# A change to a kernel

A Trainium2 kernel in raw Bass. Each change is traced through the code before it is run; then its result is given, and at the end why.

## The inputs

The reference program's inputs, by name, type and shape:

~~~text
L0_attn_x: float32 [4, 512, 128]
L0_attn_W_state: float32 [128, 128]
L0_attn_b_state: float32 [128]
L0_attn_W_gate: float32 [128, 128]
L0_attn_b_gate: float32 [128]
L0_ffn_ln1_w: float32 [128]
L0_ffn_ln1_b: float32 [128]
L0_ffn_in_proj_w: float32 [384, 128]
L0_ffn_in_proj_b: float32 [384]
L0_ffn_out_proj_w: float32 [128, 128]
L0_ffn_out_proj_b: float32 [128]
L0_ffn_ln2_w: float32 [128]
L0_ffn_ln2_b: float32 [128]
L0_ffn_router_w: float32 [8, 128]
L0_ffn_w1: float32 [8, 128, 256]
L0_ffn_w2: float32 [8, 256, 128]
L1_attn_w_qkv: float32 [128, 3072]
L1_attn_b_qkv: float32 [3072]
L1_attn_w_out: float32 [1024, 128]
L1_attn_b_out: float32 [128]
L1_ffn_Wp1: float32 [128, 128]
L1_ffn_bp1: float32 [128]
L1_ffn_Wp2: float32 [128, 8]
L1_ffn_bp2: float32 [8]
L1_ffn_W1: float32 [8, 128, 256]
L1_ffn_b1: float32 [8, 256]
L1_ffn_W2: float32 [8, 256, 128]
L1_ffn_b2: float32 [8, 128]
L1_ffn_Wo: float32 [128, 128]
L1_ffn_bo: float32 [128]
~~~

## The kernel

This version passes the check below. Parts that the changes do not touch are left out, as marked.

~~~python
from contextlib import ExitStack
import numpy as np
import concourse.bass as bass
from concourse import mybir
ALU = mybir.AluOpType
ACT = mybir.ActivationFunctionType
F32 = mybir.dt.float32
I32 = mybir.dt.int32
X = mybir.AxisListType.X
P = 128
B, T, D = 4, 512, 128
CH = T // P
BD = B * D
H0, HD0 = 16, 8
E = 8
F = 256
FT = F // P
H1, HD1 = 16, 64
PAIRS = H1 // 2
UNIT = 256
UNITS = B * T // UNIT
# ... lines 22 to 29 stand in the diff
ATT_EXP_STEP = 88
ROUTER_EXP_STEP = 198
GATE_TANH_STEP = 160
MOE_STEP = 200
MOE_PERIOD = 9
MOE_LAG = 12
MISC_BANKS = 4
MISC = ([("xnT", 0, 0), ("px", 0, 0)]
        + [(kind, c, 0) for c in range(1, CH) for kind in ("xnT", "px")]
# ... lines 39 to 42 left out
def build(nc, ins, out):
    with ExitStack() as ctx:
        def sb(name, *shape, dt=F32):
            return ctx.enter_context(nc.sbuf_tensor(name, list(shape), dt))
        def sem(name):
            return ctx.enter_context(nc.semaphore(name))
        bank = [ctx.enter_context(nc.psum_tensor(f"bank{i}", [P, 512], F32)) for i in range(8)]
        ident = sb("ident", P, P)
# ... lines 51 to 55 left out
        w1 = sb("w1", P, E * F)
# ... lines 57 to 59 left out
        w_qkv = sb("w_qkv", P, 3, H1 * HD1)
        bqk = sb("bqk", P, 2, PAIRS)
        bq8 = sb("bq8", P, PAIRS)
        bv_row = sb("bv_row", P, H1 * HD1)
        w_out = sb("w_out", P, PAIRS, D)
        own_token = sb("own_token", P, TB)
        w_p1 = sb("w_p1", P, P)
        w_p2 = sb("w_p2", P, E)
        b_p1 = sb("b_p1", P, 1)
        b_p2 = sb("b_p2", 1, E)
        w_o = sb("w_o", P, D)
        rows1 = sb("rows1", P, 2 * D)
        pos = sb("pos", P, UNITS + 1, P)
        falling = sb("falling", P, E)
        exps = sb("exps", P, B)
        def over(tensor, shape, first=0):
            flat = tensor[:]
            while len(flat.shape) > 2:
                flat = flat.rearrange("p a b c -> p a (b c)" if len(flat.shape) == 4 else "p a b -> p (a b)")
            names = "abcd"[:len(shape)]
            flat = flat[:, first:first + int(np.prod(shape))]
            return flat.rearrange(f"p ({' '.join(names)}) -> p {' '.join(names)}", **dict(zip(names, shape)))
        x_tok = sb("x_tok", P, CH, B, D)
# ... lines 83 to 91 left out
        z_tok = sb("z_tok", P, CH, B, D)
        hnT = sb("hnT", P, CH, B, P)
        heads_words = sb("heads_words", P, CH * B * 3 * D + CH * 10 * D)
# ... lines 95 to 99 left out
        sums_words = sb("sums_words", P, 2 * CH * BD)
# ... lines 101 to 107 left out
        x1 = sb("x1", P, CH, B, D)
# ... lines 109 to 114 left out
        gates = sb("gates", P, CH * B, E)
        r16 = sb("r16", P, 8, CH * B)
        xn2_tok = over(xnT, (CH, B, D))
        xn2T = sb("xn2T", P, UNITS + 1, UNIT)
        a1 = sb("a1", P, B)
# ... lines 120 to 132 stand in the diff
        d_late = sem("late_weights_loaded")
        d_exp = sem("chosen_experts_loaded")
        d_out = sem("output_stored")
        ident_zero = sem("ident_zeroed")
        consts = sem("constants_ready")
        vec = sem("vector_step")
# ... lines 139 to 164 left out
        xn2T_done = sem("xn2T_written")
        bc_done = sem("scaled_biases_ready")
        p1_ready = sem("policy_hidden_ready")
        a1_ready = sem("policy_gelu_ready")
# ... lines 169 to 175 left out
        z1_ready = sem("ffn1_sum_ready")
# ... lines 177 to 179 left out
        qT = over(heads_words, (UNIT, H1), CH * B * 3 * D)
        kT = over(sums_words, (UNIT, H1))
        xc = sb("xc", P, UNIT)
        posb = sb("posb", P, PAIRS, P)
        vt = over(xn_tok, (2, H1 * HD1))
# ... lines 185 to 216 stand in the diff
        @block.sync
        def _(sp):
            xs = ins["x"].rearrange("b (c p) d -> p c b d", p=P)
            for c in range(CH):
                sp.dma_start(x_tok[:, c], xs[:, c]).then_inc(d_x[c], 16)
                if c == 0:
# ... lines 223 to 225 left out
                    for dst, name in early:
                        sp.dma_start(dst, ins[name]).then_inc(d_early, 16)
            sp.dma_start(w1[:], ins["w1"]).then_inc(d_moe, 16)
            sp.dma_start(w2[:], ins["w2"]).then_inc(d_moe, 16)
            late = [(w_out[:], "w_out"), (bqk[:], "bqk"), (rows1[:], "rows1"), (w_p1[:], "w_p1"),
                    (w_p2[:], "w_p2"), (b_p1[:], "b_p1"), (b_p2[:], "b_p2"), (w_o[:], "w_o"),
                    (w_qkv[:], "w_qkv"), (pos[:], "pos"), (bv_row[:], "bv_row"), (own_token[:], "own_token")]
            for dst, name in late:
                sp.dma_start(dst, ins[name]).then_inc(d_late, 16)
            sp.wait_ge(hg_ready, FT * CH * E)
            wide = [HD1, UNIT // TB, TB * H1]
# ... lines 237 to 276 stand in the diff
            nc.gpsimd.memset(ident[:], 0.0).then_inc(ident_zero, 1)
            nc.gpsimd.memset(exps[:], -0.5).then_inc(consts, 1)
            gp.wait_ge(ident_zero, 1)
            nc.gpsimd.affine_select(out=ident[:], in_=ident[:], compare_op=ALU.not_equal, fill=1.0, base=0,
                                    pattern=[[-1, P]], channel_multiplier=1).then_inc(consts, 1)
            nc.gpsimd.memset(zero_state[:], 0.0).then_inc(consts, 1)
            for e in range(E):
                nc.gpsimd.memset(falling[:, e:e + 1], float(E - e)).then_inc(consts, 1)
            gp.wait_ge(consts, 3)
            steps = [0]
            def norm(ln, c, src, dst):
                gp.wait_ge(var_ready, ln * CH + c + 1)
                nc.gpsimd.tensor_tensor(rstd[:, ln, c, :], var[:, ln, c, :], exps[:], ALU.pow).then_inc(pool, 1)
                steps[0] += 1
                gp.wait_ge(pool, steps[0])
                for b in range(B):
                    nc.gpsimd.tensor_scalar(dst[:, c, b, :], src[:, c, b, :], mv[:, ln, c, b, 0:1],
                                            rstd[:, ln, c, b:b + 1], ALU.subtract, ALU.mult).then_inc(normed, 1)
# ... lines 295 to 302 left out
            for c in range(CH):
                gp.wait_ge(misc_free, MISC_AT[("qkv", c, B - 1)] + 1)
                n = 0
                for s in range(B):
                    q = qkv[:, c, s:s + 1, 0:D].broadcast_to([P, s + 1, D])
                    ins_ = nc.gpsimd.tensor_tensor(prod[:, c, n:n + s + 1, :], q, qkv[:, c, 0:s + 1, D:2 * D], ALU.mult)
# ... lines 309 to 315 left out
            for c in range(CH):
                gp.wait_ge(prob_ready, c + 1)
                n = 0
                for s in range(B):
                    for u in range(s + 1):
                        prb = sc[:, c, s, u, :].unsqueeze(2).broadcast_to([P, H0, HD0])
                        dst = att[:, c, 0, :] if s == 0 else prod[:, c, n, :]
                        ins_ = nc.gpsimd.tensor_tensor(
# ... lines 324 to 329 left out
            nc.gpsimd.memset(xn2T[:, UNITS, :], 0.0).then_inc(empty_unit, 1)
            for c in range(CH):
                norm(3, c, x_tok, xn2_tok)
                gp.wait_ge(normed, (3 * CH + c + 1) * B)
                if c == 0:
                    gp.wait_ge(bc_done, 1)
                nc.gpsimd.tensor_tensor(
                    xnb2[:, c], xn2_tok[:, c], rows1[:, D:2 * D].unsqueeze(1).broadcast_to([P, B, D]),
                    ALU.add).then_inc(xnb2_ready, 1)
            def positions_of(chunk):
# ... lines 340 to 357 stand in the diff
                n = MISC_AT[use]
                if n >= MISC_BANKS:
                    pe.wait_ge(misc_free, n - MISC_BANKS + 1)
                return misc_bank(use)
            def turn(dst, src):
                for b in range(B):
                    mm = pe.transpose(dst[:, b * P:(b + 1) * P], src[:, b, :], ident[:])
                return mm
# ... lines 366 to 368 left out
            def proj_px(c):
                dst = fill(("px", c, 0))
# ... lines 371 to 389 left out
            def per_token(use, lhs, rhs, n):
                dst = fill(use)
                for b in range(B):
                    mm = pe.matmul(dst[:, b * n:(b + 1) * n], lhs[:, b, :], rhs, start=(b == 0), stop=(b == B - 1),
                                   skip_group_check=True)
# ... lines 395 to 416 left out
            def mix_out(i):
# ... lines 418 to 421 left out
                for f in range(FT):
                    for b in range(B):
                        mm = pe.matmul(bank[5 + i % 2][:, b * D:(b + 1) * D],
# ... lines 425 to 427 left out
            def turn_state(c):
# ... lines 429 to 431 left out
                turn(bank[7], state[:, c]).then_inc(sT_ready, 1)
            def turn_xn2(c):
                pe.wait_ge(normed, B * (3 * CH + c + 1))
                pe.wait_ge(sT_free, c + 1)
                turn(bank[7], xn2_tok[:, c]).then_inc(xn2T_ready, 1)
# ... lines 437 to 445 left out
                    turn_xn2(i // E - 1)
            turn_state(CH - 1)
            turn_xn2(CH - 1)
            pe.wait_ge(xn2T_done, CH)
# ... lines 450 to 537 stand in the diff
                if b >= 2:
                    pe.wait_ge(r_done, b - 1)
                for f in range(FT):
                    mm = pe.matmul(bank[5 + b % 2][:], ew[:, b, F + f * D:F + (f + 1) * D], hg1[:, b, f, :],
                                   start=(f == 0), stop=(f == FT - 1))
                mm.then_inc(r_ready, 1)
# ... lines 544 to 552 stand in the diff
                for c in range(CH):
                    if t == ATT_EXP_STEP + 6 * c:
                        act.wait_ge(sc_ready, c + 1)
                        nc.scalar.activation(sc[:, c].rearrange("p a b h -> p (a b h)"),
                                             sc[:, c].rearrange("p a b h -> p (a b h)"), ACT.Exp,
                                             scale=float(HD0) ** -0.5).then_inc(pe_ready, 1)
                    if t == GATE_TANH_STEP + c:
                        act.wait_ge(misc_free, MISC_AT[("gate", c, 0)] + 1)
                        nc.scalar.activation(tg[:, c], tg[:, c], ACT.Tanh, scale=0.5).then_inc(tg_ready, 1)
                    if t == MOE_STEP + MOE_PERIOD * E * (c + 1) + MOE_LAG:
                        act.wait_ge(z_ready, c + 1)
                        nc.scalar.activation(tz[:, c], x1[:, c], ACT.Tanh, scale=0.5).then_inc(tz_ready, 1)
                if t == ROUTER_EXP_STEP:
                    act.wait_ge(lg_ready, 1)
                    nc.scalar.activation(ex[:], ex[:], ACT.Exp).then_inc(ex_ready, 1)
                i, r = divmod(t - MOE_STEP, MOE_PERIOD)
                if 0 <= i < CH * E and r in (0, 4):
                    n = FT * i + r // 4
# ... lines 571 to 573 left out
                    nc.scalar.activation(hg[:, n % 4, :], bank[1 + n % 4][:], ACT.Gelu).then_inc(hg_ready, 1)
            for t in range(T):
                act.wait_ge(chain_sum, t + 1)
                nc.scalar.activation(state[:, t // P, :, t % P], bank[0][:, 0:B], ACT.Tanh).then_inc(chain_state, 1)
                side(t)
# ... lines 579 to 629 stand in the diff
            def own(ins_):
                count[0] += 1
                ins_.then_inc(vec, 1)
                return count[0]
            def stats_of(ln, c, src, b):
                own(nc.vector.bn_stats(stats[:, ln, c, b, :], src[:, c, b, :]))
            def aggr_of(ln, c, b, done):
                dve.wait_ge(vec, done)
                return own(nc.vector.bn_aggr(mv[:, ln, c, b, :], stats[:, ln, c, b, :]))
            def variance(ln, c, done):
                dve.wait_ge(vec, done)
                nc.vector.tensor_scalar(var[:, ln, c, :], mv[:, ln, c, :, 1], EPS, None, ALU.add).then_inc(var_ready, 1)
# ... lines 642 to 644 left out
            def flat(t):
                return t.rearrange("p b t -> p (b t)")
            def ln_stats(ln, c, src):
# ... lines 648 to 650 left out
                base = count[0] - B
                for b in range(B):
                    last = aggr_of(ln, c, b, base + b + 1)
# ... lines 654 to 697 left out
            def side():
# ... lines 699 to 722 left out
                for c in range(CH):
                    dve.wait_ge(qk_prod, c + 1)
                    n = 0
                    for s in range(B):
                        last = own(nc.vector.tensor_reduce(
# ... lines 728 to 732 left out
                    last = own(nc.vector.tensor_reduce(mx0[:, c], sc[:, c].rearrange("p s u h -> p s h u"), X, ALU.max))
# ... lines 734 to 739 left out
                for c in range(CH):
                    yield from until(ATT_EXP_STEP + 6 * c + 1)
                    dve.wait_ge(pe_ready, c + 1)
                    last = own(nc.vector.tensor_reduce(rs0[:, c], sc[:, c].rearrange("p s u h -> p s h u"), X, ALU.add))
# ... lines 744 to 840 left out
                last = [None] * B
                for i in range(CH * E):
# ... lines 843 to 845 left out
                    for b in range(B):
                        if e:
                            dve.wait_ge(vec, last[b])
                        ins_ = nc.vector.scalar_tensor_tensor(
# ... lines 850 to 869 left out
            for t in range(T):
# ... lines 871 to 879 left out
                nc.vector.tensor_tensor(bank[0][:, 0:B], px[:, t // P, :, t % P], prev, ALU.add).then_inc(chain_sum, 1)
                slot[0] = t
                next(work, None)
            slot[0] = 10 ** 6
            for _ in work:
                pass
# ... lines 886 to 894 stand in the diff
            dve.wait_ge(vec, m)
            m = own(nc.vector.tensor_tensor(eq, lgs, rt[:, 2, :, 0:1].broadcast_to([1, B, E]), ALU.is_equal))
            dve.wait_ge(vec, m)
            m = own(nc.vector.tensor_tensor(eq, eq, falling[0:1, :].unsqueeze(1).broadcast_to([1, B, E]), ALU.mult))
            dve.wait_ge(vec, m)
# ... lines 900 to 958 stand in the diff
                nc.vector.tensor_scalar(rT[:, b, :], bank[5 + b % 2][:], ew[:, b, 2 * F + 2:2 * F + 3], None,
                                        ALU.add).then_inc(r_done, 1)
# ... lines 961 to 977 stand in the diff
    ang = (p * div).astype(np.float32)
    pe = np.zeros((T, HD1), np.float32)
    pe[:, 0::2] = np.sin(ang)
    pe[:, 1::2] = np.cos(ang)
    both = np.concatenate([pe.T, pe.T], 0).reshape(P, CH, P)
    return np.concatenate([both.repeat(2, 1), both[:, :1]], 1)
def block_masks():
    own = np.zeros((HD1, TB, H1), np.float32)
    own[np.arange(TB), np.arange(TB)] = 1.0
# ... lines 987 to 989 left out
def kernel(**inputs):
# ... lines 991 to 993 left out
    def rows(*vs):
# ... lines 995 to 1003 left out
    data = {
# ... lines 1005 to 1016 left out
        "w_out": a["L1_attn_w_out"].reshape(PAIRS, P, D).transpose(1, 0, 2),
        "w_p1": a["L1_ffn_Wp1"], "w_p2": a["L1_ffn_Wp2"], "b_p1": a["L1_ffn_bp1"][:, None],
        "b_p2": a["L1_ffn_bp2"][None, :], "w_o": a["L1_ffn_Wo"],
        "rows1": rows(a["L1_attn_b_out"], a["L1_ffn_bo"]),
        "experts": experts, "pos": positions(),
    }
    nc = bacc.Bacc("TRN2", target_bir_lowering=False, num_devices=1)
    arrays, ins = {}, {}
    for name, v in data.items():
# ... lines 1026 to 1032 stand in the diff
~~~

## The check

Each version is built for the chip and then run in the instruction-level simulator with its race detector on. The run must end, and the outputs must be finite and agree with the reference within bounds. A version can fail by a data race, a semaphore race, a deadlock, NaN or inf, wrong values, a read of memory that it has not written, or a refusal by the build. The simulator fills memory that was never written with NaN and refuses most reads of bytes that still belong to an earlier tile.

## Change 1, to the kernel above

~~~diff
--- before.py
+++ after.py
@@ -22,8 +22,7 @@
 TB = P // H1
 KB = UNIT // TB
 MB = KB // 4
-PROJ = 12
-PR_USES = PROJ + 2
+OB = MB // 2
 EPS = 1e-5
 NEG = -3.0e38
 MASKED = -1.0e30
@@ -120,13 +119,12 @@
         rt = sb("rt", 1, 6, B, E)
         sel = sb("sel", 1, B, dt=I32)
         ew = sb("ew", P, B, 2 * F + 3)
-        hg1 = over(sums_words, (B, FT, T))
-        rT = over(z_tok, (B, T))
+        hg1 = over(heads_words, (B, FT, T))
+        rT = over(heads_words, (B, T), B * FT * T)
         xnb2 = over(px, (CH, B, D))
-        z1 = over(w1, (CH, B, D))
+        z1 = over(x1, (CH, B, D))
         tz1 = over(state, (CH, B, D))
         s_all = over(hnT, (CH, B, D))
-        y_all = over(s_all, (CH, B, D))
         d_x = [sem(f"x_loaded{c}") for c in range(CH)]
         d_early = sem("early_weights_loaded")
         d_moe = sem("moe_weights_loaded")
@@ -185,32 +183,47 @@
         vb = over(w2, (KB, HD1))
         sc1 = over(heads_words, (KB, H1), CH * B * 3 * D + UNIT * H1)
         m1 = over(heads_words, (3, KB), CH * B * 3 * D + UNIT * H1 + KB * H1)
-        pex = over(w1, (2, 4, P)).rearrange("p r k (t g) -> p r k t g", t=TB)
-        ptT = over(w1, (2, 4, P), 8 * P)
+        pex = over(w1, (4, 4, P)).rearrange("p r k (t g) -> p r k t g", t=TB)
+        ptT = over(heads_words, (2, 4, P))
         onT = over(z_tok, (UNIT, PAIRS))
         v_dram = nc.dram_tensor("v_by_token", (2, P, H1 * HD1), F32, kind="Internal").ap()
         S, TR, O, PR = bank[0:2], bank[2:4], [bank[4], bank[7]], bank[5:7]
+        FB = [bank[2], bank[3], bank[4], bank[7]]
         empty_unit = sem("empty_unit_ready")
         masks_in = sem("masks_loaded")
         xc_ready = sem("unit_staged")
         posb_ready = sem("positions_ready")
-        pr_ready = sem("projection_ready")
-        pr_free = sem("projection_read")
+        q_ready = sem("q_projected")
+        q_free = sem("q_copied")
+        k_ready = sem("k_projected")
+        k_free = sem("k_copied")
+        v_ready = sem("v_projected")
+        v_free = sem("v_copied")
         v_out = sem("v_stored")
         v_in = sem("v_by_block_loaded")
         vb_free = sem("v_by_block_used")
+        v_made = sem("v_of_next_unit_made")
         score = sem("scores_ready")
         sc_max = sem("block_scores_ready")
         sc_sub = sem("unit_scores_centred")
         sc_exp = sem("unit_exp_ready")
         prob = sem("unit_probs_ready")
         small = sem("softmax_step")
-        spread = sem("probs_spread")
+        spread_v = sem("vector_spread_probs")
+        spread_p = sem("gpsimd_spread_probs")
         turned = sem("probs_turned")
         tcopy = sem("turned_probs_copied")
         pvd = sem("pv_ready")
-        ocopy = sem("pv_copied")
-        y_done = sem("chunk_output_ready")
+        even_copied = sem("values_of_even_heads_copied")
+        odd_copied = sem("values_of_odd_heads_copied")
+        s_ready = sem("attention_output_ready")
+        s_free = sem("attention_output_read")
+        gated = sem("output_step")
+        y_done = sem("unit_output_ready")
+        def copy_of(n, half, h):
+            src = O[n % 2][half * HD1:(half + 1) * HD1, :].rearrange("p (k t q h) -> p k t q h", k=4, t=TB, h=2)
+            dst = onT[h * HD1:(h + 1) * HD1, n * 64:(n + 1) * 64, :].rearrange("p (k j t) q -> p k j (t q)", k=4, j=2)
+            return dst[:, :, half, :], src[:, :, :, :, h].rearrange("p k t q -> p k (t q)")
         block = ctx.enter_context(nc.Block())
         def misc_bank(use):
             return bank[1 + MISC_AT[use] % MISC_BANKS]
@@ -237,40 +250,47 @@
             for dst, name in ((qT, "mask_q"), (kT, "mask_k")):
                 sp.dma_start(dst[HD1:P].rearrange("p (k t) h -> p k (t h)", t=TB),
                              ins[name].unsqueeze(1).broadcast_to(wide)).then_inc(masks_in, 16)
+            sp.wait_ge(empty_unit, 1)
+            sp.wait_ge(xn2T_done, 1)
+            sp.dma_start(xc[:], xn2T[:, 0, :]).then_inc(xc_ready, 16)
+            def v_store():
+                sp.dma_start(v_dram.rearrange("b p n -> p b n"), vt[:]).then_inc(v_out, 16)
+            def v_load():
+                sp.dma_start(vb[:], v_dram.rearrange("b (k t) (g d) -> (t g) (b k) d", t=TB, d=HD1)
+                             ).then_inc(v_in, 16)
+            def y_store(u):
+                sp.dma_start(out[bass.ds(u, 1), :, :, :].rearrange("u b p d -> p (u b) d"),
+                             s_all[:].rearrange("p c b d -> p (c b) d")[:, bass.ds(2 * u, 2), :]).then_inc(d_out, 16)
+            sp.wait_ge(v_free, 4)
+            v_store()
+            sp.wait_ge(v_ready, 4)
             sp.wait_ge(xn2T_done, CH)
-            sp.dma_start(xc[:], xn2T[:, 0, :]).then_inc(xc_ready, 16)
+            sp.dma_start(xc[:], xn2T[:, 1, :]).then_inc(xc_ready, 16)
             sp.wait_ge(sel_ready, 1)
             for b in range(B):
                 e = sp.value_load(sel[0:1, b:b + 1], min_val=0, max_val=E - 1)
                 sp.dma_start(ew[:, b, :], ins["experts"][bass.ds(e, 1), :, :].rearrange("e p n -> (e p) n")
                              ).then_inc(d_exp, 16)
-            def v_store():
-                sp.dma_start(v_dram.rearrange("b p n -> p b n"), vt[:]).then_inc(v_out, 16)
-            def v_load():
-                sp.dma_start(vb[:], v_dram.rearrange("b (k t) (g d) -> (t g) (b k) d", t=TB, d=HD1)
-                             ).then_inc(v_in, 16)
-            sp.wait_ge(pr_free, 12)
-            v_store()
             sp.wait_ge(v_out, 16)
             v_load()
-            sp.wait_ge(empty_unit, 1)
-            with sp.Fori(0, UNITS) as u:
-                sp.wait_ge(pr_ready, u * PR_USES + 12)
-                sp.dma_start(xc[:], xn2T[:, bass.ds(u + 1, 1), :].rearrange("p a t -> p (a t)")
-                             ).then_inc(xc_ready, 16)
-                sp.wait_ge(pr_free, u * PR_USES + 24)
+            with sp.Fori(0, UNITS - 1) as u:
+                sp.wait_ge(v_free, 4 * u + 8)
+                sp.sem_inc(v_made, 1)
                 sp.wait_ge(v_in, u * 16 + 16)
                 v_store()
+                sp.dma_start(xc[:], xn2T[:, bass.ds(u + 2, 1), :].rearrange("p a t -> p (a t)")
+                             ).then_inc(xc_ready, 16)
                 sp.wait_ge(v_out, u * 16 + 32)
-                sp.wait_ge(pvd, u * MB + MB + 1)
+                sp.wait_ge(pvd, u * MB + MB + 2)
                 sp.sem_inc(vb_free, 1)
                 v_load()
-            sp.wait_ge(v_in, 16 * (UNITS + 1))
-            ys = out.rearrange("b (c p) d -> p c b d", p=P)
-            for c in range(CH):
-                sp.wait_ge(y_done, c + 1)
-                sp.dma_start(ys[:, c], y_all[:, c]).then_inc(d_out, 16)
-            sp.wait_ge(d_out, 16 * CH)
+                sp.wait_ge(y_done, u + 1)
+                y_store(u)
+            sp.wait_ge(v_in, 16 * UNITS)
+            sp.wait_ge(xc_ready, 16 * (UNITS + 1))
+            sp.wait_ge(y_done, UNITS)
+            y_store(UNITS - 1)
+            sp.wait_ge(d_out, 16 * UNITS)
         N_EARLY, N_MOE, N_LATE = 7 * 16, 2 * 16, 12 * 16
         @block.gpsimd
         def _(gp):
@@ -340,18 +360,26 @@
                 nc.gpsimd.tensor_tensor(posb[:], chunk.broadcast_to([P, PAIRS, P]),
                                         bqk[:, 1, :].unsqueeze(2).broadcast_to([P, PAIRS, P]),
                                         ALU.add).then_inc(posb_ready, 1)
+            def spread_pool(u, m):
+                gp.wait_ge(turned, u * MB + m + 1)
+                nc.gpsimd.tensor_tensor(
+                    pex[:, m % 4], sc1[:, 4 * m:4 * m + 4, :].unsqueeze(2).broadcast_to([P, 4, TB, H1]),
+                    own_token[:].unsqueeze(1).unsqueeze(3).broadcast_to([P, 4, TB, H1]), ALU.mult).then_inc(spread_p, 1)
             gp.wait_ge(d_late, N_LATE)
             positions_of(pos[:, 0:1, :])
-            gp.sem_inc(spread, 1)
-            with gp.Fori(0, UNITS) as u:
-                gp.wait_ge(pr_free, u * PR_USES + 8)
-                positions_of(pos[:, bass.ds(u + 1, 1), :])
+            gp.wait_ge(k_free, 4)
+            positions_of(pos[:, 1:2, :])
+            with gp.Fori(0, UNITS - 1) as u:
                 gp.wait_ge(prob, u + 1)
-                for m in range(MB):
-                    gp.wait_ge(turned, u * MB + max(m, 1))
-                    nc.gpsimd.tensor_tensor(
-                        pex[:, m % 2], sc1[:, 4 * m:4 * m + 4, :].unsqueeze(2).broadcast_to([P, 4, TB, H1]),
-                        own_token[:].unsqueeze(1).unsqueeze(3).broadcast_to([P, 4, TB, H1]), ALU.mult).then_inc(spread, 1)
+                spread_pool(u, 1)
+                spread_pool(u, 3)
+                gp.wait_ge(k_free, 4 * u + 8)
+                positions_of(pos[:, bass.ds(u + 2, 1), :])
+                spread_pool(u, 5)
+                spread_pool(u, 7)
+            gp.wait_ge(prob, UNITS)
+            for m in range(1, MB, 2):
+                spread_pool(UNITS - 1, m)
         @block.tensor
         def _(pe):
             def fill(use):
@@ -450,88 +478,91 @@
             pe.wait_ge(y_free, CH * E)
             pe.wait_ge(d_late, N_LATE)
             xn2T_cb = xn2T[:, 0:UNITS, :].rearrange("p u t -> p (u t)").rearrange("p (c b t) -> p c b t", c=CH, b=B)
-            pe.matmul(bank[5][:, 0:B], w_p1[:], xn2T_cb[:, CH - 1, :, P - 1], start=True, stop=True).then_inc(p1_ready, 1)
+            pe.matmul(bank[7][:, 0:B], w_p1[:], xn2T_cb[:, CH - 1, :, P - 1], start=True, stop=True).then_inc(p1_ready, 1)
+            def project(u, first=False):
+                pe.wait_ge(xc_ready, u * 16 + 16)
+                for quad in range(4):
+                    for part, (ready, free) in enumerate(((q_ready, q_free), (k_ready, k_free))):
+                        if quad:
+                            pe.wait_ge(free, 4 * u + quad)
+                        elif not first:
+                            pe.wait_ge(s_free, 2 * (u - 1) + part + 1)
+                        for j in range(2):
+                            col = (2 * quad + j) * P
+                            mm = pe.matmul(PR[part][:, j * UNIT:(j + 1) * UNIT], w_qkv[:, part, col:col + P], xc[:],
+                                           start=(j == 0), stop=(j == 1), skip_group_check=True)
+                        mm.then_inc(ready, 1)
+                for n in range(4):
+                    b, half = divmod(n, 2)
+                    if n < 2:
+                        pe.wait_ge((q_free, k_free)[n], 4 * u + 4)
+                    else:
+                        pe.wait_ge(v_free, 4 * u + n - 1)
+                    pe.matmul(PR[half][:], xc[:, b * P:(b + 1) * P], w_qkv[:, 2, half * 512:(half + 1) * 512],
+                              start=True, stop=True).then_inc(v_ready, 1)
+            def scores(u, m, first=False):
+                if not first or m >= 2:
+                    pe.wait_ge(sc_max, u * MB + m - 1)
+                for i in range(4):
+                    cols = slice((4 * m + i) * TB, (4 * m + i + 1) * TB)
+                    mm = pe.matmul(S[m % 2][:, i * P:(i + 1) * P], qT[:, cols, :].rearrange("p t h -> p (t h)"),
+                                   kT[:, cols, :].rearrange("p t h -> p (t h)"),
+                                   start=(i == 0), stop=(i == 3), skip_group_check=True)
+                mm.then_inc(score, 1)
+            def turn_probs(u, m):
+                pe.wait_ge((spread_v, spread_p)[m % 2], u * (MB // 2) + m // 2 + 1)
+                pe.wait_ge(tcopy, u * MB + m + 1)
+                for i in range(4):
+                    mm = pe.transpose(TR[m % 2][:, i * P:(i + 1) * P],
+                                      pex[:, m % 4, i].rearrange("p t g -> p (t g)"), ident[:])
+                mm.then_inc(turned, 1)
+            def values(u):
+                turn_probs(u, 0)
+                for m in range(MB):
+                    if m + 1 < MB:
+                        turn_probs(u, m + 1)
+                    if m == 0:
+                        pe.wait_ge(v_in, u * 16 + 16)
+                    pe.wait_ge(tcopy, u * MB + m + 3)
+                    if m % 2 == 0:
+                        pe.wait_ge(even_copied, u * OB + m // 2 + 1)
+                        pe.wait_ge(odd_copied, u * OB + m // 2 + 1)
+                    for i in range(4):
+                        half, col = i % 2, 2 * (m % 2) + i // 2
+                        mm = pe.matmul(O[m // 2 % 2][half * HD1:(half + 1) * HD1, col * P:(col + 1) * P],
+                                       vb[:, 4 * m + i, :], ptT[:, m % 2, i], start=(col == 0), stop=(col == 3),
+                                       skip_group_check=True)
+                    mm.then_inc(pvd, 1)
+            def attention_out(u, b, last=False):
+                pe.wait_ge(even_copied, u * OB + 2 * b + 4)
+                pe.wait_ge(odd_copied, u * OB + 2 * b + 4)
+                if last:
+                    pe.wait_ge(s_free, 2 * u + b + 1)
+                else:
+                    pe.wait_ge(v_free, 4 * u + 7 + b)
+                for p in range(PAIRS):
+                    mm = pe.matmul(PR[b][:, 0:D], onT[:, b * P:(b + 1) * P, p], w_out[:, p, :],
+                                   start=(p == 0), stop=(p == PAIRS - 1))
+                mm.then_inc(s_ready, 1)
+            project(0, first=True)
             pe.wait_ge(a1_ready, 1)
             for b in range(B):
-                mm = pe.matmul(bank[6][0:1, b * E:(b + 1) * E], a1[:, b:b + 1], w_p2[:],
+                mm = pe.matmul(bank[4][0:1, b * E:(b + 1) * E], a1[:, b:b + 1], w_p2[:],
                                start=(b == 0), stop=(b == B - 1), skip_group_check=True)
             mm.then_inc(p2_ready, 1)
-            def project(count, before):
-                for n in range(12):
-                    if n >= 2 or before:
-                        pe.wait_ge(pr_free, count(n - 1))
-                    dst = PR[n % 2]
-                    if n < 8:
-                        part, quad = divmod(n, 4)
-                        for j in range(2):
-                            first = (2 * quad + j) * P
-                            mm = pe.matmul(dst[:, j * UNIT:(j + 1) * UNIT], w_qkv[:, part, first:first + P], xc[:],
-                                           start=(j == 0), stop=(j == 1), skip_group_check=True)
-                    else:
-                        b, half = divmod(n - 8, 2)
-                        mm = pe.matmul(dst[:], xc[:, b * P:(b + 1) * P], w_qkv[:, 2, half * 512:(half + 1) * 512],
-                                       start=True, stop=True)
-                    mm.then_inc(pr_ready, 1)
-            pe.wait_ge(xc_ready, 16)
+            pe.wait_ge(masks_in, 32)
+            pe.wait_ge(k_free, 4)
+            for m in range(MB):
+                scores(0, m, first=True)
             pe.wait_ge(sel_ready, 1)
-            project(lambda n: n, 0)
-            pe.wait_ge(masks_in, 32)
-            pe.sem_inc(turned, 1)
-            pe.sem_inc(pvd, 1)
-            with pe.Fori(0, UNITS) as u:
-                base = u * PR_USES
-                pe.wait_ge(pr_free, base + 8)
-                for m in range(MB):
-                    pe.wait_ge(sc_max, u * MB + max(m, 1))
-                    for i in range(4):
-                        cols = slice((4 * m + i) * TB, (4 * m + i + 1) * TB)
-                        mm = pe.matmul(S[m % 2][:, i * P:(i + 1) * P], qT[:, cols, :].rearrange("p t h -> p (t h)"),
-                                       kT[:, cols, :].rearrange("p t h -> p (t h)"),
-                                       start=(i == 0), stop=(i == 3), skip_group_check=True)
-                    mm.then_inc(score, 1)
-                pe.wait_ge(xc_ready, u * 16 + 32)
-                project(lambda n: base + PROJ + n, 1)
-                def turn_probs(m):
-                    pe.wait_ge(spread, u * MB + m + 2)
-                    pe.wait_ge(tcopy, u * MB + max(m, 1))
-                    for i in range(4):
-                        mm = pe.transpose(TR[m % 2][:, i * P:(i + 1) * P],
-                                          pex[:, m % 2, i].rearrange("p t g -> p (t g)"), ident[:])
-                    mm.then_inc(turned, 1)
-                turn_probs(0)
-                for m in range(MB):
-                    if m + 1 < MB:
-                        turn_probs(m + 1)
-                    if m == 0:
-                        pe.wait_ge(v_in, u * 16 + 16)
-                    pe.wait_ge(tcopy, u * MB + m + 2)
-                    if m % 2 == 0:
-                        pe.wait_ge(ocopy, u * (MB // 2) + max(m // 2, 1))
-                    for i in range(4):
-                        k = 4 * m + i
-                        for h in range(2):
-                            mm = pe.matmul(O[m // 2 % 2][h * HD1:(h + 1) * HD1, (k % 8) * 64:(k % 8 + 1) * 64],
-                                           vb[:, k, :], ptT[:, m % 2, i, h:P:2], start=(k % 8 == 0), stop=(k % 8 == 7),
-                                           skip_group_check=True)
-                    mm.then_inc(pvd, 1)
-                    if m in (5, MB - 1):
-                        b = m // 6
-                        pe.wait_ge(ocopy, u * (MB // 2) + 2 * b + 3)
-                        pe.wait_ge(pr_free, base + 2 * PROJ - 1 + b)
-                        for p in range(PAIRS):
-                            mm = pe.matmul(PR[b][:, 0:D], onT[:, b * P:(b + 1) * P, p], w_out[:, p, :],
-                                           start=(p == 0), stop=(p == PAIRS - 1))
-                        mm.then_inc(pr_ready, 1)
+            pe.wait_ge(v_free, 4)
             for b in range(B):
                 pe.wait_ge(d_exp, 16 * B)
-                if b == 0:
-                    pe.wait_ge(pr_free, UNITS * PR_USES + PROJ)
-                    pe.wait_ge(ocopy, UNITS * MB // 2 + 1)
                 for f in range(FT):
                     n = b * FT + f
                     if n >= 4:
                         pe.wait_ge(f_gelu, n - 3)
-                    pe.matmul(bank[1 + n % 4][:], ew[:, b, f * P:(f + 1) * P], xn2T_cb[:, :, b, :],
+                    pe.matmul(FB[n % 4][:], ew[:, b, f * P:(f + 1) * P], xn2T_cb[:, :, b, :],
                               start=True, stop=True).then_inc(f_ready, 1)
             for b in range(B):
                 pe.wait_ge(f_gelu, FT * (b + 1))
@@ -544,9 +575,24 @@
             for b in range(B):
                 pe.wait_ge(r_done, b + 1)
                 for t in range(CH):
-                    mm = pe.matmul(bank[1 + b][:, t * D:(t + 1) * D], rT[:, b, t * P:(t + 1) * P], w_o[:],
+                    mm = pe.matmul(FB[b][:, t * D:(t + 1) * D], rT[:, b, t * P:(t + 1) * P], w_o[:],
                                    start=(t == 0), stop=(t == CH - 1), skip_group_check=True)
                 mm.then_inc(o_ready, 1)
+            pe.wait_ge(z1_ready, B)
+            pe.sem_inc(turned, 4)
+            pe.sem_inc(pvd, 2)
+            pe.sem_inc(s_ready, 2)
+            with pe.Fori(0, UNITS - 1) as u:
+                project(u + 1)
+                values(u)
+                attention_out(u, 0)
+                for m in range(MB):
+                    scores(u + 1, m)
+                    if m == 1:
+                        attention_out(u, 1)
+            values(UNITS - 1)
+            for b in range(2):
+                attention_out(UNITS - 1, b, last=True)
         @block.scalar
         def _(act):
             def side(t):
@@ -579,51 +625,56 @@
             for t in range(T, MOE_STEP + MOE_PERIOD * E * CH + MOE_LAG + 1):
                 side(t)
             act.wait_ge(p1_ready, 1)
-            nc.scalar.activation(a1[:], bank[5][:, 0:B], ACT.Gelu, bias=b_p1[:]).then_inc(a1_ready, 1)
-            def q_copy(quad, src):
-                for j in range(2):
-                    for h in range(2):
-                        pair = 2 * quad + j
-                        rows = slice(h * HD1, (h + 1) * HD1)
-                        q = nc.scalar.activation(qT[0:HD1, :, 2 * pair + h], src[rows, j * UNIT:(j + 1) * UNIT],
-                                                 ACT.Identity, bias=bq8[rows, pair:pair + 1], scale=float(HD1) ** -0.5)
-                q.then_inc(pr_free, 1)
-            def o_copy(u, n):
-                act.wait_ge(pvd, u * MB + 2 * n + 3)
-                if n == 0:
-                    act.wait_ge(pr_ready, u * PR_USES + PROJ)
-                nc.scalar.copy(onT[:, n * 64:(n + 1) * 64, :].rearrange("p t h -> p (t h)"), O[n % 2][:]).then_inc(ocopy, 1)
-            act.wait_ge(bc_done, 2)
-            act.sem_inc(tcopy, 1)
-            act.sem_inc(ocopy, 1)
-            for quad in range(4):
-                act.wait_ge(pr_ready, quad + 1)
-                q_copy(quad, PR[quad % 2])
-            with act.Fori(0, UNITS) as u:
-                base = u * PR_USES + PROJ
-                act.wait_ge(sc_sub, u + 1)
-                nc.scalar.activation(sc1[:], sc1[:], ACT.Exp).then_inc(sc_exp, 1)
+            nc.scalar.activation(a1[:], bank[7][:, 0:B], ACT.Gelu, bias=b_p1[:]).then_inc(a1_ready, 1)
+            def q_copy(u):
                 for quad in range(4):
-                    act.wait_ge(pr_ready, base + quad + 1)
-                    act.wait_ge(pr_free, base + quad)
-                    q_copy(quad, PR[quad % 2])
+                    act.wait_ge(q_ready, 4 * u + quad + 1)
+                    for j in range(2):
+                        for h in range(2):
+                            pair = 2 * quad + j
+                            rows = slice(h * HD1, (h + 1) * HD1)
+                            q = nc.scalar.activation(qT[0:HD1, :, 2 * pair + h], PR[0][rows, j * UNIT:(j + 1) * UNIT],
+                                                     ACT.Identity, bias=bq8[rows, pair:pair + 1],
+                                                     scale=float(HD1) ** -0.5)
+                    q.then_inc(q_free, 1)
+            def even_copy(u, n):
+                act.wait_ge(pvd, u * MB + 2 * n + 4)
+                if n % 2 == 0:
+                    act.wait_ge(s_ready, 2 * u + n // 2 + 1)
+                for half in range(2):
+                    dst, src = copy_of(n, half, 0)
+                    o = nc.scalar.copy(dst, src)
+                o.then_inc(even_copied, 1)
+            def values(u):
                 for m in range(MB):
-                    act.wait_ge(turned, u * MB + m + 2)
-                    act.wait_ge(pvd, u * MB + max(m, 1))
+                    act.wait_ge(turned, u * MB + m + 5)
+                    act.wait_ge(pvd, u * MB + m + 1)
                     nc.scalar.copy(ptT[:, m % 2].rearrange("p k c -> p (k c)"), TR[m % 2][:]).then_inc(tcopy, 1)
                     if m >= 2 and m % 2 == 0:
-                        o_copy(u, m // 2 - 1)
-                o_copy(u, MB // 2 - 1)
+                        even_copy(u, m // 2 - 1)
+                even_copy(u, OB - 1)
+            act.wait_ge(bc_done, 2)
+            q_copy(0)
             act.wait_ge(d_exp, 16 * B)
             for b in range(B):
                 for f in range(FT):
                     n = b * FT + f
                     act.wait_ge(f_ready, n + 1)
-                    nc.scalar.activation(hg1[:, b, f, :], bank[1 + n % 4][:], ACT.Gelu,
+                    nc.scalar.activation(hg1[:, b, f, :], FB[n % 4][:], ACT.Gelu,
                                          bias=ew[:, b, 2 * F + f:2 * F + f + 1]).then_inc(f_gelu, 1)
             act.wait_ge(z1_ready, B)
             for c in range(CH):
                 nc.scalar.activation(tz1[:, c], z1[:, c], ACT.Tanh, scale=0.5).then_inc(tz1_ready, 1)
+            act.sem_inc(tcopy, 2)
+            act.sem_inc(even_copied, 2)
+            with act.Fori(0, UNITS - 1) as u:
+                act.wait_ge(sc_sub, u + 1)
+                nc.scalar.activation(sc1[:], sc1[:], ACT.Exp).then_inc(sc_exp, 1)
+                q_copy(u + 1)
+                values(u)
+            act.wait_ge(sc_sub, UNITS)
+            nc.scalar.activation(sc1[:], sc1[:], ACT.Exp).then_inc(sc_exp, 1)
+            values(UNITS - 1)
         @block.vector
         def _(dve):
             count = [0]
@@ -886,9 +937,78 @@
             for _ in prep(CH - 1):
                 pass
             evac_xn2T(CH - 1)
+            def k_copy(u, quad):
+                dve.wait_ge(k_ready, 4 * u + quad + 1)
+                if quad == 0:
+                    dve.wait_ge(posb_ready, u + 1)
+                for h in range(2):
+                    rows = slice(h * HD1, (h + 1) * HD1)
+                    pairs = slice(2 * quad, 2 * quad + 2)
+                    for b in range(2):
+                        k = nc.vector.tensor_tensor(
+                            kT[0:HD1, b * P:(b + 1) * P, 4 * quad + h:4 * quad + h + 3:2].rearrange("p t j -> p j t"),
+                            PR[1][rows, :].rearrange("p (j b t) -> p j b t", j=2, b=2)[:, :, b, :],
+                            posb[rows, pairs, :], ALU.add)
+                k.then_inc(k_free, 1)
+            def v_copy(u, n):
+                b, half = divmod(n, 2)
+                cols = slice(half * 512, (half + 1) * 512)
+                dve.wait_ge(v_ready, 4 * u + n + 1)
+                nc.vector.tensor_tensor(vt[:, b, cols], PR[half][:], bv_row[:, cols], ALU.add).then_inc(v_free, 1)
+            def per_block(t):
+                return t.unsqueeze(2).broadcast_to([P, KB, H1])
+            def block_scores(u, m):
+                dve.wait_ge(score, u * MB + m + 1)
+                nc.vector.tensor_reduce(sc1[:, 4 * m:4 * m + 4, :],
+                                        S[m % 2][:].rearrange("p (k t g) -> p k g t", k=4, t=TB), X, ALU.max
+                                        ).then_inc(sc_max, 1)
+            def centre(u):
+                dve.wait_ge(sc_max, u * MB + MB)
+                nc.vector.tensor_reduce(m1[:, 0], sc1[:], X, ALU.max).then_inc(small, 1)
+                dve.wait_ge(small, u * 3 + 1)
+                nc.vector.tensor_tensor(sc1[:], sc1[:], per_block(m1[:, 0]), ALU.subtract).then_inc(sc_sub, 1)
+            def probs(u):
+                dve.wait_ge(sc_exp, u + 1)
+                nc.vector.tensor_reduce(m1[:, 1], sc1[:], X, ALU.add).then_inc(small, 1)
+                dve.wait_ge(small, u * 3 + 2)
+                nc.vector.reciprocal(m1[:, 2], m1[:, 1]).then_inc(small, 1)
+                dve.wait_ge(small, u * 3 + 3)
+                nc.vector.tensor_tensor(sc1[:], sc1[:], per_block(m1[:, 2]), ALU.mult).then_inc(prob, 1)
+            def spread_vector(u, m):
+                if m == 0:
+                    dve.wait_ge(prob, u + 1)
+                dve.wait_ge(turned, u * MB + m + 1)
+                nc.vector.tensor_tensor(
+                    pex[:, m % 4], sc1[:, 4 * m:4 * m + 4, :].unsqueeze(2).broadcast_to([P, 4, TB, H1]),
+                    own_token[:].unsqueeze(1).unsqueeze(3).broadcast_to([P, 4, TB, H1]), ALU.mult).then_inc(spread_v, 1)
+            def odd_copy(u, n):
+                dve.wait_ge(pvd, u * MB + 2 * n + 4)
+                if n % 2 == 0:
+                    dve.wait_ge(s_ready, 2 * u + n // 2 + 1)
+                for half in range(2):
+                    dst, src = copy_of(n, half, 1)
+                    o = nc.vector.tensor_copy(dst, src)
+                o.then_inc(odd_copied, 1)
+            def tile_of(t, n):
+                return t[:].rearrange("p c b d -> p (c b) d")[:, bass.ds(n, 1), :].rearrange("p a d -> p (a d)")
+            def output(u, b):
+                dve.wait_ge(s_ready, 2 * u + b + 3)
+                s = tile_of(s_all, 2 * u + b)
+                nc.vector.tensor_tensor(s, PR[b][:, 0:D], rows1[:, 0:D], ALU.add).then_inc(s_free, 1)
+                dve.wait_ge(s_free, 2 * u + b + 3)
+                nc.vector.scalar_tensor_tensor(out=s, in0=s, scalar=0.5, in1=tile_of(z1, 2 * u + b),
+                                               op0=ALU.mult, op1=ALU.mult).then_inc(gated, 1)
+                dve.wait_ge(gated, 2 * u + b + 1)
+                y = nc.vector.tensor_tensor(s, s, tile_of(x_tok, 2 * u + b), ALU.add)
+                if b:
+                    y.then_inc(y_done, 1)
+            for quad in range(4):
+                k_copy(0, quad)
+            for n in range(4):
+                v_copy(0, n)
             dve.wait_ge(p2_ready, 1)
             lgs, eq = rt[:, 0], rt[:, 1]
-            m = own(nc.vector.tensor_tensor(lgs, bank[6][0:1, 0:B * E].rearrange("p (b e) -> p b e", b=B),
+            m = own(nc.vector.tensor_tensor(lgs, bank[4][0:1, 0:B * E].rearrange("p (b e) -> p b e", b=B),
                                             b_p2[:].unsqueeze(1).broadcast_to([1, B, E]), ALU.add))
             dve.wait_ge(vec, m)
             m = own(nc.vector.tensor_reduce(rt[:, 2, :, 0], lgs, X, ALU.max))
@@ -900,59 +1020,9 @@
             m = own(nc.vector.tensor_reduce(rt[:, 3, :, 0], eq, X, ALU.max))
             dve.wait_ge(vec, m)
             nc.vector.tensor_scalar(sel[:], rt[:, 3, :, 0], -1.0, float(E), ALU.mult, ALU.add).then_inc(sel_ready, 1)
-            def k_copy(quad, src):
-                for h in range(2):
-                    rows = slice(h * HD1, (h + 1) * HD1)
-                    pairs = slice(2 * quad, 2 * quad + 2)
-                    for b in range(2):
-                        k = nc.vector.tensor_tensor(
-                            kT[0:HD1, b * P:(b + 1) * P, 4 * quad + h:4 * quad + h + 3:2].rearrange("p t j -> p j t"),
-                            src[rows, :].rearrange("p (j b t) -> p j b t", j=2, b=2)[:, :, b, :],
-                            posb[rows, pairs, :], ALU.add)
-                k.then_inc(pr_free, 1)
-            def v_copy(n, src):
-                b, half = divmod(n, 2)
-                cols = slice(half * 512, (half + 1) * 512)
-                nc.vector.tensor_tensor(vt[:, b, cols], src[:], bv_row[:, cols], ALU.add).then_inc(pr_free, 1)
-            dve.sem_inc(sc_max, 1)
-            dve.wait_ge(posb_ready, 1)
-            for n in range(4, 12):
-                dve.wait_ge(pr_ready, n + 1)
-                dve.wait_ge(pr_free, n)
-                k_copy(n - 4, PR[n % 2]) if n < 8 else v_copy(n - 8, PR[n % 2])
-            def per_block(t):
-                return t.unsqueeze(2).broadcast_to([P, KB, H1])
-            with dve.Fori(0, UNITS) as u:
-                base = u * PR_USES + PROJ
-                for m in range(MB):
-                    dve.wait_ge(score, u * MB + m + 1)
-                    if m == 0:
-                        dve.wait_ge(spread, u * MB + 1)
-                    nc.vector.tensor_reduce(sc1[:, 4 * m:4 * m + 4, :],
-                                            S[m % 2][:].rearrange("p (k t g) -> p k g t", k=4, t=TB), X, ALU.max
-                                            ).then_inc(sc_max, 1)
-                dve.wait_ge(sc_max, u * MB + MB + 1)
-                nc.vector.tensor_reduce(m1[:, 0], sc1[:], X, ALU.max).then_inc(small, 1)
-                dve.wait_ge(small, u * 3 + 1)
-                nc.vector.tensor_tensor(sc1[:], sc1[:], per_block(m1[:, 0]), ALU.subtract).then_inc(sc_sub, 1)
-                dve.wait_ge(sc_exp, u + 1)
-                nc.vector.tensor_reduce(m1[:, 1], sc1[:], X, ALU.add).then_inc(small, 1)
-                dve.wait_ge(small, u * 3 + 2)
-                nc.vector.reciprocal(m1[:, 2], m1[:, 1]).then_inc(small, 1)
-                dve.wait_ge(small, u * 3 + 3)
-                nc.vector.tensor_tensor(sc1[:], sc1[:], per_block(m1[:, 2]), ALU.mult).then_inc(prob, 1)
-                dve.wait_ge(posb_ready, u + 2)
-                for n in range(4, 12):
-                    dve.wait_ge(pr_ready, base + n + 1)
-                    dve.wait_ge(pr_free, base + n)
-                    if n == 8:
-                        dve.wait_ge(v_out, u * 16 + 16)
-                    k_copy(n - 4, PR[n % 2]) if n < 8 else v_copy(n - 8, PR[n % 2])
-                for b in range(2):
-                    dve.wait_ge(pr_ready, base + 12 + b + 1)
-                    s_tile = s_all[:].rearrange("p c b d -> p (c b) d")[:, bass.ds(2 * u + b, 1), :]
-                    nc.vector.tensor_tensor(s_tile.rearrange("p a d -> p (a d)"), PR[b][:, 0:D], rows1[:, 0:D],
-                                            ALU.add).then_inc(pr_free, 1)
+            for m in range(MB):
+                block_scores(0, m)
+            centre(0)
             dve.wait_ge(d_exp, 16 * B)
             for b in range(B):
                 dve.wait_ge(r_ready, b + 1)
@@ -961,17 +1031,49 @@
             dve.wait_ge(xnb2_ready, CH)
             for b in range(B):
                 dve.wait_ge(o_ready, b + 1)
-                nc.vector.scalar_tensor_tensor(out=z1[:, :, b, :], in0=bank[1 + b][:].rearrange("p (c d) -> p c d", c=CH),
+                nc.vector.scalar_tensor_tensor(out=z1[:, :, b, :], in0=FB[b][:].rearrange("p (c d) -> p c d", c=CH),
                                                scalar=0.3, in1=xnb2[:, :, b, :], op0=ALU.mult, op1=ALU.add).then_inc(z1_ready, 1)
             for c in range(CH):
                 dve.wait_ge(tz1_ready, c + 1)
                 m = own(nc.vector.scalar_tensor_tensor(out=flat(z1[:, c]), in0=flat(tz1[:, c]), scalar=1.0, in1=flat(z1[:, c]),
                                                        op0=ALU.add, op1=ALU.mult))
-                dve.wait_ge(vec, m)
-                m = own(nc.vector.scalar_tensor_tensor(out=flat(z1[:, c]), in0=flat(z1[:, c]), scalar=0.5, in1=flat(s_all[:, c]),
-                                                       op0=ALU.mult, op1=ALU.mult))
-                dve.wait_ge(vec, m)
-                nc.vector.tensor_tensor(flat(y_all[:, c]), flat(z1[:, c]), flat(x_tok[:, c]), ALU.add).then_inc(y_done, 1)
+            dve.wait_ge(vec, m)
+            dve.sem_inc(s_free, 2)
+            dve.sem_inc(odd_copied, 2)
+            def unit(u, last=False):
+                probs(u)
+                spread_vector(u, 0)
+                if last:
+                    spread_vector(u, 2)
+                else:
+                    for quad in range(4):
+                        k_copy(u + 1, quad)
+                        if quad == 1:
+                            spread_vector(u, 2)
+                    for n in range(4):
+                        if n == 0:
+                            dve.wait_ge(v_out, u * 16 + 16)
+                        v_copy(u + 1, n)
+                spread_vector(u, 4)
+                odd_copy(u, 0)
+                spread_vector(u, 6)
+                for n in range(1, OB):
+                    odd_copy(u, n)
+                output(u, 0)
+                if last:
+                    output(u, 1)
+                    return
+                for m in range(MB):
+                    if m == 0:
+                        dve.wait_ge(spread_v, u * (MB // 2) + MB // 2)
+                        dve.wait_ge(spread_p, u * (MB // 2) + MB // 2)
+                    block_scores(u + 1, m)
+                    if m == 1:
+                        output(u, 1)
+                centre(u + 1)
+            with dve.Fori(0, UNITS - 1) as u:
+                unit(u)
+            unit(UNITS - 1, last=True)
 def positions():
     p = np.arange(T, dtype=np.float32)[:, None]
     div = np.exp(np.arange(0, HD1, 2, dtype=np.float32) * np.float32(-(np.log(10000.0) / HD1))).astype(np.float32)
@@ -1026,7 +1128,7 @@
         v = np.ascontiguousarray(v)
         arrays[f"in_{name}"] = v
         ins[name] = nc.dram_tensor(f"in_{name}", v.shape, mybir.dt.from_np(v.dtype), kind="ExternalInput").ap()
-    out = nc.dram_tensor("out_x", (B, T, D), F32, kind="ExternalOutput").ap()
+    out = nc.dram_tensor("out_x", (UNITS, 2, P, D), F32, kind="ExternalOutput").ap()
     build(nc, ins, out)
     r = run_bass_kernel_spmd(nc, [arrays], core_ids=[0])
-    return r.results[0]["out_x"]
+    return r.results[0]["out_x"].reshape(CH, B, P, D).transpose(1, 0, 2, 3).reshape(B, T, D)
~~~

### Trace

1. The diff, hunk by hunk.
 - Constants: PROJ and PR_USES go; OB = MB // 2. TB=8, KB=32, MB=8, OB=4, UNITS=8.
 - Overlays: hg1 and rT move to heads_words, z1 to x1, pex takes all of w1 with four slots, ptT goes to heads_words word 0, y_all is removed.
 - Semaphores: the pr_* pair splits into q/k/v ready and free; s_*, even_copied and odd_copied, spread_v and spread_p are new. FB = banks 2, 3, 4, 7. copy_of is added.
 - Sync: early unit loads, and a store of each unit.
 - GpSimd: odd spreads and positions.
 - TensorE: project, scores, turn_probs, values and attention_out; the FFN now comes before the loop.
 - ScalarE: q_copy, even_copy, values.
 - VectorE: k/v copies, scores, even spreads, odd_copy, output.
 - Host: output layout.

2. Do the overlays collide? hg1 is 4·2·512 = 4096 words at 0 and rT is 2048 at 4096, ending at 6144, where qT begins. qT ends at 10240, sc1 at 10752 and m1 at 10848, of 11264. Of these, ptT (1024 words) shares only hg1. ScalarE writes it after a `turned` that TensorE raises past `pe.wait_ge(z1_ready, B)`, hence after hg1's matmuls. pex is 4·4·128 = 2048 words, exactly E*F. kT no longer shares with hg1, as is needed now that scores(0) precedes the FFN. Closed on the printed lines; early readers of x1 are partly left out.

3. First trip of projection. xc holds unit 0 after `xn2T_done` 1: a chunk is 512 columns, two units. Q goes to bank 5 and K to bank 6, each later quad waiting `free >= quad`. V n=0 waits q_free 4, n=1 k_free 4, n=2 v_free 1, n=3 v_free 2, which are the previous reads of those banks. Sync reloads xc after `v_ready` 4, so every matmul reading it is done. The reload in loop trip u waits v_free 4u+8. Its last index is 6+2 = 8, the extra unit; nine loads give 144, which the closing wait asks for.

4. Banks around the FFN. p1 uses bank 7 and p2 bank 4; `a1_ready` and `sel_ready` are waited before FB writes them. Banks 5 and 6 are covered by `pe.wait_ge(v_free, 4)`. Banks 2, 3, 4 and 7 are read out by z1 before `z1_ready` B, which TensorE waits before the loop. Bank 1 holds only scores by then. No overlap.

5. Seeds and counts.
 - `turned` starts at 4: spread m waits 8u+m+1, meaning transpose m-4 is done. For u=1, m=0 this is 9, or five transposes of unit 0, the last user of slot 0 being m=4.
 - `tcopy` starts at 2: turn m waits 8u+m+1 (copy m-2), PV waits 8u+m+3.
 - `pvd` starts at 2: copy m waits 8u+m+1 (PV m-2).
 - s_free starts at 2: project(u+1) waits 2u+1 and 2u+2, the outputs of unit u-1.
 - attention_out waits v_free 4u+7+b, the last V reads of those banks.
 - Last trip: s_free 14+b+1 matches output(6,b).
 All agree.

6. Could the new order deadlock? VectorE in unit u finishes k_copy and v_copy of u+1 before spread 4, which needs turned 8u+5, transpose 0 of u. TensorE reaches that after project(u+1), whose needs include those copies and ScalarE's q_copy. odd_copy 0 needs PV 1, which needs spreads 0 to 2 only. PV 4 needs copies of n=0, issued by then on both engines. block_scores(u+1,0) and (u+1,1) free the banks for scores 2 and 3, and attention_out(u,1) sits after scores 1 as output(u,1) sits after block 1. No cycle.

7. sc1, qT, kT and v_dram reuse. block_scores(u+1) waits spread_v and spread_p at 4u+4. q_copy(u+1) follows q_ready from matmuls issued after scores(u); the Trainium skill states that matmuls complete in program order. v_copy(u+1) waits `v_out` 16u+16, v_store waits v_in 16u+16, and v_load waits pvd 8u+10. Eight loads reach 128. Closed.

8. Are the values laid out right? Block 4m+i lands at half i%2, column 2(m%2)+i//2, so local block = 2·col+half. copy_of puts it at (k, j=half) of 64 tokens, with heads split as q and h. `start=(col == 0)` fires once for each half; the halves are different quadrants, so neither clears the other. Shapes [64,4,64] match. The formula (tanh+1)·z·0.5·s + x and the output reshape also match.

9. Who reads banks 4 and 7 after PV? ScalarE runs `even_copy`, `act.wait_ge(pvd, u * MB + 2 * n + 4)`; VectorE runs `odd_copy` with `dve.wait_ge(pvd, u * MB + 2 * n + 4)`. Both take `O[n % 2][half * HD1:(half + 1) * HD1, :]`, half 0 then half 1, differing only in h, a column step. For u=0, n=0, both become free at pvd 4 on bank 4, partitions 0-63: the same bank and quadrants. Does any line order one after the other? The s_ready wait (≥ 2u+n//2+1) is the same for both, and neither engine waits for the other's even_copied or odd_copied. The previous version had one reader, ScalarE's o_copy. ScalarE may be held by a ptT copy first, or VectorE by an earlier spread, but that is timing, not order. The Trainium skill's PSUM page says that ScalarE-read against VectorE-read on one bank × quadrant raises PSUM_COLLISION, disjoint columns included. Open: a bank conflict that nothing orders, at each of n=0..3 in all eight units.

10. Is the same true elsewhere? ScalarE reads bank 5 for Q while VectorE reads bank 6 for K; V takes over bank 5 only after q_free. Transposes are read by ScalarE alone, scores and outputs by VectorE alone. The O banks are the only shared ones.

11. Weighing. Counts, overlays, values and progress hold. The one fault is the pair of unordered reads of an O bank by two engines, possible on 32 occasions and likely to overlap because both await the same pvd value. The remaining doubt is whether the check counts two reads as a conflict; if it does not, the version should pass. The expected first failure is a PSUM bank conflict at even_copy(0,0) against odd_copy(0,0).

Verdict before the run: it fails with a data race (chance of passing: 46 in 100).

### Result

The version failed with a data race.

~~~text
PsumBankConflict: PSUM bank conflict (core 0): DVE READ(bank4) and the earlier Activation READ(bank4) both use PSUM bank 4, partitions 0-31, and nothing orders them: the earlier instruction is Activation instruction #639 and engine DVE is only synchronized with Activation instructions through #637.
Prior Instruction I-3072 : ACT TensorCopy wait:S[attention_output_ready]>=R[Activation_tmp_3069] out=[dt.float32@z_tok_set:[[2048, 64], [128, 4], [1, 64]]] in=[dt.float32@bank4_set:[[512, 64], [2, 256]]] 
Current Instruction I-5200 : DVE TensorCopy wait:S[attention_output_ready]>=R[DVE_tmp_5197] out=[dt.float32@z_tok_set+131072:[[2048, 64], [128, 4], [1, 64]]] in=[dt.float32@bank4_set+1:[[512, 64], [2, 256]]] 
~~~

## Trying a fix

Step 9 found this. The message's pair is `even_copy` (Activation #639, I-3072) and `odd_copy` (DVE, I-5200) on bank 4, partitions 0-31; DVE is synchronized only through #637. With PV writing the O banks as it does here, a repair that keeps the split by h must order the pair for each n. Waiting on `even_copied` in the shared `odd_copy` covers both O banks and every unit.

~~~diff
--- before.py
+++ after.py
@@ -984,4 +984,5 @@
             def odd_copy(u, n):
                 dve.wait_ge(pvd, u * MB + 2 * n + 4)
+                dve.wait_ge(even_copied, u * OB + n + 3)
                 if n % 2 == 0:
                     dve.wait_ge(s_ready, 2 * u + n // 2 + 1)
~~~

`even_copied` is seeded with 2, so u * OB + n + 3 means that even_copy(u, n) is complete. The next even copy of that bank follows a PV that waited for both copies. The new risk is deadlock: even_copy(u, 0) needs only spreads 0 to 2, and even_copy(u, 1) needs spread 4, all issued by VectorE or GpSimd without the held copy. Later copies follow spread 6. No cycle appears; a fault hidden behind this one remains possible. Chance of passing: 86 in 100.

The patched version passed the check.

The run confirms that one wait in `odd_copy` closes the conflict and adds neither a deadlock nor another reported fault; the patched version was not run on a chip. The wait orders more than is needed: VectorE's `half` 0 read also waits for ScalarE's `half` 1 read, which is in other quadrants. It gives up the overlap of the two engines' copies of one `n`, but keeps the split of the work.

## Why change 1 failed

The deciding rule is on the Trainium skill's PSUM page: two engines may not access one bank × 32-partition quadrant at once, reads against reads included, and disjoint columns do not help. Before the change these banks had one reader after PV, ScalarE's `o_copy`. A chip would be harmed too when the reads overlap: the page records PSUM_COLLISION and mostly wrong data for ScalarE-read with VectorE-read.

The trace in hindsight. Step 9 decided it: the equal waits on both engines with no wait between them. The doubt in step 11, whether the check counts two reads, is settled: it does. One false phrase, step 10: "The O banks are the only shared ones". Bank 5 is read by both engines as well, by `q_copy` and then by `v_copy` and `output`, and banks 2, 3, 4 and 7 by both in the FFN; these are ordered by semaphores, so the O banks are the only ones read by both without order. The counts recomputed in steps 3, 5 and 7 hold, as does 32 = 4 × 8. Step 6 found no cycle, and the patched version, which adds one more wait, also ran to the end. Step 2 rests partly on left-out early readers of `x1`.

To carry over. When a PSUM evacuation is split between ScalarE and VectorE and nothing orders the two engines' reads, directly or through another engine, check that their reads lie in different banks or different 32-partition quadrants; splitting by columns is not enough.
